# A change to a kernel

A Trainium2 kernel in Tile for eight cores. Each change is traced through the code before it is run; then its result is given, and at the end why.

## The inputs

From the reference program:

~~~python
kernel_name = 'mk_decoder_preln_d1_seqx_r8_3c7f6a'
~~~

The reference program's inputs, by name, type and shape, before any split over the cores:

~~~text
x: bfloat16 [64, 128, 128]
ctx_1024: bfloat16 [64, 77, 128]
L0_attn_Wq: bfloat16 [128, 128]
L0_attn_bq: bfloat16 [128]
L0_attn_Wk: bfloat16 [128, 128]
L0_attn_bk: bfloat16 [128]
L0_attn_Wv: bfloat16 [128, 128]
L0_attn_bv: bfloat16 [128]
L0_attn_Wo: bfloat16 [128, 128]
L0_attn_bo: bfloat16 [128]
L0_xattn_Wq: bfloat16 [16, 128, 8]
L0_xattn_bq: bfloat16 [16, 8]
L0_xattn_Wk: bfloat16 [16, 128, 8]
L0_xattn_bk: bfloat16 [16, 8]
L0_xattn_Wv: bfloat16 [16, 128, 8]
L0_xattn_bv: bfloat16 [16, 8]
L0_xattn_Wo: bfloat16 [128, 128]
L0_xattn_bo: bfloat16 [128]
L0_ffn_router_w: bfloat16 [128, 8]
L0_ffn_up_w: bfloat16 [7, 128, 512]
L0_ffn_gate_w: bfloat16 [7, 128, 512]
L0_ffn_down_w: bfloat16 [7, 512, 128]
L0_ffn_shared_up_w: bfloat16 [128, 512]
L0_ffn_shared_gate_w: bfloat16 [128, 512]
L0_ffn_shared_down_w: bfloat16 [512, 128]
~~~

## The kernel

This version passes the check below.

~~~python
import numpy as np
import ml_dtypes
import concourse.bass as bass
from concourse import mybir
from concourse.libnrt import get_dma_mask_from_physical, logical_to_physical_core_id, PhysicalAddress
BF = mybir.dt.bfloat16
F32 = mybir.dt.float32
ACT = mybir.ActivationFunctionType
OP = mybir.AluOpType
AX = mybir.AxisListType
PSUM = bass.MemoryType.PSUM
ALL = ("core_a", "core_b", "hbm")
NB, S, D, H, DH, T = 8, 128, 128, 16, 8, 77
NE, HID = 8, 512
SCALE = DH ** -0.5
def input_shard_spec():
    return {"x": (ALL, None, None), "ctx_1024": (ALL, None, None)}
def _consts():
    p = np.arange(128)
    d = p % 8
    ident = np.eye(128, dtype=np.float32)
    rot_t = np.zeros((128, 128), np.float32)
    for e in range(128):
        if e % 8 < 4:
            rot_t[e + 4, e] = -1.0
        else:
            rot_t[e - 4, e] = 1.0
    ones_m = np.zeros((128, 4, 32), np.float32)
    for j in range(4):
        ones_m[:, j, 8 * j:8 * j + 8] = 1.0
    ones_row = np.ones((128, 256), np.float32)
    cb = np.concatenate([ident, rot_t, ones_m.reshape(128, 128), ones_row], 1).astype(ml_dtypes.bfloat16)
    inv = 1.0 / 10000.0 ** ((d % 4).astype(np.float32) / 4.0)
    ang = inv[:, None].astype(np.float32) * np.arange(128, dtype=np.float32)[None, :]
    hm = np.stack([(p % 32) // 8 == j for j in range(4)], 1).astype(np.float32)
    cf = np.concatenate([np.cos(ang), np.sin(ang), hm], 1).astype(np.float32)
    return cb, cf
def kernel(tc, ins, outs):
    nc = tc.nc
    out = outs[0]
    cb_np, cf_np = _consts()
    cb_d = nc.inline_tensor(cb_np, name="cst_b")
    cf_d = nc.inline_tensor(cf_np, name="cst_f")
    from contextlib import ExitStack
    with ExitStack() as es:
        cp = es.enter_context(tc.tile_pool(name="const", bufs=1))
        wk = es.enter_context(tc.tile_pool(name="work", bufs=2))
        x_sb = cp.tile([128, NB, D], BF, name="x_sb")
        xr = ins["x"][:, :, :].rearrange("b s d -> s b d")
        cb = cp.tile([128, 640], BF, name="cb")
        cf = cp.tile([128, 260], F32, name="cf")
        wq = cp.tile([128, 4, 128], BF, name="wq")
        brow = cp.tile([1, 8, 128], BF, name="brow")
        ctx_sb = cp.tile([T, NB, D], BF, name="ctx_sb")
        xw = cp.tile([128, 4, 128], BF, name="xw")
        rw = cp.tile([128, NE], BF, name="rw")
        upw = cp.tile([128, NE, HID], BF, name="upw")
        gtw = cp.tile([128, NE, HID], BF, name="gtw")
        dnw = cp.tile([128, NE, 4, D], BF, name="dnw")
        def row(eng, i, ap):
            eng.dma_start(brow[:, i], ap.rearrange("(o d) -> o d", o=1))
        nc.sync.dma_start(x_sb[:, 0:2], xr[:, 0:2])
        nc.scalar.dma_start(cb[:], cb_d[:, :])
        nc.sync.dma_start(wq[:, 0], ins["L0_attn_Wq"][:, :])
        nc.sync.dma_start(wq[:, 1], ins["L0_attn_Wk"][:, :])
        row(nc.gpsimd, 0, ins["L0_attn_bq"][:])
        row(nc.gpsimd, 1, ins["L0_attn_bk"][:])
        nc.scalar.dma_start(cf[:], cf_d[:, :])
        nc.sync.dma_start(x_sb[:, 2:8], xr[:, 2:8])
        nc.sync.dma_start(wq[:, 2], ins["L0_attn_Wv"][:, :])
        nc.sync.dma_start(wq[:, 3], ins["L0_attn_Wo"][:, :])
        nc.scalar.preload_act_table_set("natural_log_exp_and_others")
        row(nc.sync, 2, ins["L0_attn_bv"][:])
        row(nc.sync, 3, ins["L0_attn_bo"][:])
        nc.sync.dma_start(ctx_sb[:], ins["ctx_1024"][:, :, :].rearrange("b s d -> s b d"))
        for i, n in enumerate(["Wk", "Wv", "Wq"]):
            nc.gpsimd.dma_start(xw[:, (i + 1) % 3].rearrange("d (h k) -> d h k", h=H), ins["L0_xattn_" + n][:, :, :].rearrange("h d k -> d h k"))
        for i, n in enumerate(["bq", "bk", "bv"]):
            row(nc.sync, 4 + i, ins["L0_xattn_" + n][:, :].rearrange("h k -> (h k)"))
        row(nc.sync, 7, ins["L0_xattn_bo"][:])
        nc.sync.dma_start(xw[:, 3], ins["L0_xattn_Wo"][:, :])
        nc.sync.dma_start(rw[:], ins["L0_ffn_router_w"][:, :])
        nc.sync.dma_start(gtw[:, 7], ins["L0_ffn_shared_gate_w"][:, :])
        nc.sync.dma_start(upw[:, 7], ins["L0_ffn_shared_up_w"][:, :])
        nc.sync.dma_start(dnw[:, 7], ins["L0_ffn_shared_down_w"][:, :].rearrange("(c h) d -> h c d", h=128))
        nc.sync.dma_start(gtw[:, 0:7], ins["L0_ffn_gate_w"][:, :, :].rearrange("e d h -> d e h"))
        nc.sync.dma_start(upw[:, 0:7], ins["L0_ffn_up_w"][:, :, :].rearrange("e d h -> d e h"))
        for e in range(7):
            nc.sync.dma_start(dnw[:, e], ins["L0_ffn_down_w"][e, :, :].rearrange("(c h) d -> h c d", h=128))
        ident, rot2, ones_r = cb[:, 0:128], cb[:, 0:256], cb[:, 384:512]
        rot_t = cb[:, 128:256]
        csT, hm = cf[:, 0:256].rearrange("p (z s) -> p z s", z=2), cf[:, 256:260]
        ones256 = cb[0:1, 384:640]
        wT = cp.tile([128, 6, 128], BF, name="wT")
        bcol = cp.tile([128, 8], F32, name="bcol")
        bcb = cp.tile([128, 6], BF, name="bcb")
        crow = cp.tile([1, 2, 128], BF, name="crow")
        rrow = cp.tile([1, 2, 128], BF, name="rrow")
        x1 = cp.tile([128, NB, D], F32, name="x1")
        x2 = cp.tile([128, NB, D], F32, name="x2")
        yT = cp.tile([128, 3, NB * S], BF, name="yT")
        vm = cp.tile([128, NB, H, 9], BF, name="vm")
        kT = cp.tile([128, NB * S], BF, name="kT")
        qbd = cp.tile([128, 2, 4, NB * S], BF, name="qbd")
        ctxT = cp.tile([128, NB * T], BF, name="ctxT")
        kxT = cp.tile([128, NB * T], BF, name="kxT")
        vx = cp.tile([T, NB, H, 9], BF, name="vx")
        eps = cp.tile([128, 1], F32, name="eps")
        nc.vector.memset(eps[:], 1e-5)
        nc.vector.memset(vm[:, :, :, 8:9], 1.0)
        nc.vector.memset(vx[:, :, :, 8:9], 1.0)
        stage = cp.tile([128, 8, NB * D], BF, name="stage")
        with tc.tile_pool(name="pt", bufs=2, space=PSUM) as pt, tc.tile_pool(name="spool", bufs=2, space=PSUM) as spool, \
                tc.tile_pool(name="opool", bufs=1, space=PSUM) as opool, tc.tile_pool(name="fpool", bufs=1, space=PSUM) as fpool, tc.tile_pool(name="ppool", bufs=4) as ppool:
            one11 = cb[0:1, 384:385]
            def bias_cols(ps, lo, idx):
                for i, bi in enumerate(idx):
                    nc.tensor.matmul(ps[:, lo + i:lo + i + 1], brow[:, bi], one11, start=True, stop=True)
            def wprep_qk():
                wps = pt.tile([128, 512], F32, name="wps", tag="pt")
                nc.tensor.matmul(wps[:, 0:256], wq[:, 0], rot2, start=True, stop=True)
                nc.vector.tensor_copy(wT[:, 0:2].rearrange("p a b -> p (a b)"), wps[:, 0:256])
                nc.tensor.matmul(wps[:, 256:512], wq[:, 1], rot2, start=True, stop=True)
                nc.scalar.copy(wT[:, 2:4].rearrange("p a b -> p (a b)"), wps[:, 256:512])
                bps = pt.tile([128, 512], F32, name="bps", tag="pt")
                bias_cols(bps, 0, [0, 1])
                nc.vector.tensor_copy(bcb[:, 0:2], bps[:, 0:2])
                for w in range(2):
                    nc.tensor.matmul(bps[0:1, 128 + 128 * w:256 + 128 * w], bcb[:, w:w + 1], rot_t, start=True, stop=True)
                nc.vector.tensor_copy(rrow[:].rearrange("p a b -> p (a b)"), bps[0:1, 128:384])
            def wprep_vo():
                wps = pt.tile([128, 512], F32, name="wps2", tag="pt")
                nc.tensor.matmul(wps[:, 0:128], wq[:, 2], ident, start=True, stop=True)
                nc.tensor.matmul(wps[:, 128:256], wq[:, 3], ident, start=True, stop=True)
                nc.scalar.copy(wT[:, 4:6].rearrange("p a b -> p (a b)"), wps[:, 0:256])
            def wprep_x():
                bps = pt.tile([128, 512], F32, name="bps2", tag="pt")
                bias_cols(bps, 0, [4, 5, 2, 6])
                nc.vector.tensor_copy(bcol[:, 4:6], bps[:, 0:2])
                nc.vector.tensor_copy(bcb[:, 4:6], bps[:, 2:4])
                nc.tensor.matmul(bps[0:1, 128:256], bcb[:, 4:5], wT[:, 5], start=True, stop=True)
                nc.tensor.matmul(bps[0:1, 256:384], bcb[:, 5:6], xw[:, 3], start=True, stop=True)
                nc.vector.tensor_tensor(crow[:, 0], bps[0:1, 128:256], brow[:, 3], op=OP.add)
                nc.vector.tensor_tensor(crow[:, 1], bps[0:1, 256:384], brow[:, 7], op=OP.add)
            def layernorm(src, p, ph, y=None):
                mv = wk.tile([128, 2, 2], F32, name="mv", bufs=4)
                st = wk.tile([128, 2, 6], F32, name="st", bufs=4)
                for i in range(2):
                    nc.vector.bn_stats(st[:, i], src[:, 2 * p + i])
                    nc.vector.bn_aggr(mv[:, i], st[:, i])
                lv = wk.tile([128, 2], F32, name="lv", bufs=4)
                nc.scalar.activation(lv[:], mv[:, :, 1], ACT.Ln, bias=eps[:])
                rstd = wk.tile([128, 2], F32, name="rstd", bufs=4)
                nc.scalar.activation(rstd[:], lv[:], ACT.Exp, scale=-0.5)
                if y is None:
                    y = wk.tile([128, 2, D], BF, name="y", bufs=3)
                for i in range(2):
                    nc.vector.tensor_scalar(y[:, i], src[:, 2 * p + i], mv[:, i, 0:1], rstd[:, i:i + 1], op0=OP.subtract, op1=OP.mult)
                tp = pt.tile([128, 512], BF, name="tp", tag="pt")
                for i in range(2):
                    nc.tensor.transpose(tp[:, i * 128:(i + 1) * 128], y[:, i], ident)
                nc.vector.tensor_copy(yT[:, ph, p * 256:(p + 1) * 256], tp[:, 0:256])
                return y
            def masks(ph, p, qr, npool):
                for j in range(4):
                    qo = qbd[:, ph, j, p * 256:(p + 1) * 256]
                    if j < npool:
                        nc.gpsimd.tensor_scalar(qo, qr[:], hm[:, j:j + 1], 1.0, op0=OP.mult, op1=OP.mult)
                    else:
                        nc.vector.tensor_scalar(qo, qr[:], hm[:, j:j + 1], None, op0=OP.mult)
            def prep(p):
                layernorm(x_sb, p, 0)
                ps = slice(p * 256, (p + 1) * 256)
                for w in range(2):
                    qp = pt.tile([128, 2, 256], F32, name="qp", tag="pt")
                    tt = wk.tile([128, 2, 256], BF, name="tt", bufs=4)
                    for z in range(2):
                        nc.tensor.matmul(qp[:, z], (brow if z == 0 else rrow)[:, w], ones256, start=True, stop=False)
                        nc.tensor.matmul(qp[:, z], wT[:, 2 * w + z], yT[:, 0, ps], start=False, stop=True)
                    nc.vector.tensor_tensor(tt[:].rearrange("p z (b s) -> p z b s", b=2), qp[:].rearrange("p z (b s) -> p z b s", b=2),
                                            csT.unsqueeze(2).to_broadcast([128, 2, 2, 128]), op=OP.mult)
                    if w == 0:
                        qr = wk.tile([128, 256], BF, name="qr", bufs=3)
                        nc.vector.tensor_tensor(qr[:], tt[:, 0], tt[:, 1], op=OP.add)
                        masks(0, p, qr, 0 if p == 0 else 1)
                    else:
                        nc.vector.tensor_tensor(kT[:, ps], tt[:, 0], tt[:, 1], op=OP.add)
            def prep_v(p):
                vp = pt.tile([128, 2, 128], F32, name="vp", tag="pt")
                for i in range(2):
                    nc.tensor.matmul(vp[:, i], yT[:, 0, (2 * p + i) * 128:(2 * p + i + 1) * 128], wT[:, 4], start=True, stop=True)
                nc.vector.tensor_copy(vm[:, 2 * p:2 * p + 2, :, 0:8].rearrange("p b h d -> p (b h) d"), vp[:].rearrange("p b (h d) -> p (b h) d", h=H))
            def xprep(p):
                layernorm(x1, p, 1)
                qp = pt.tile([128, 256], F32, name="xqp", tag="pt")
                nc.tensor.matmul(qp[:], xw[:, 0], yT[:, 1, p * 256:(p + 1) * 256], start=True, stop=True)
                qr = wk.tile([128, 256], BF, name="qr", bufs=3)
                nc.vector.tensor_scalar(qr[:], qp[:], bcol[:, 4:5], None, op0=OP.add)
                masks(1, p, qr, 1 if p == 0 else 4)
            def ctx_prep(g):
                tp = pt.tile([128, 512], BF, name="tp", tag="pt")
                for i in range(4):
                    nc.tensor.transpose(tp[:, i * 80:i * 80 + T], ctx_sb[:, g * 4 + i], ident[0:T, 0:T])
                nc.vector.tensor_copy(ctxT[:, g * 4 * T:(g + 1) * 4 * T].rearrange("p (b t) -> p b t", b=4), tp[:, 0:320].rearrange("p (b t) -> p b t", b=4)[:, :, 0:T])
                n4 = 4 * T
                kp = pt.tile([128, 512], F32, name="kp", tag="pt")
                nc.tensor.matmul(kp[:, 0:n4], xw[:, 1], ctxT[:, g * n4:(g + 1) * n4], start=True, stop=True)
                nc.vector.tensor_scalar(kxT[:, g * n4:(g + 1) * n4], kp[:, 0:n4], bcol[:, 5:6], None, op0=OP.add)
                vp = pt.tile([128, 4, 128], F32, name="vxp", tag="pt")
                for i in range(4):
                    b = g * 4 + i
                    nc.tensor.matmul(vp[0:T, i], ctxT[:, b * T:(b + 1) * T], xw[:, 2], start=True, stop=True)
                nc.vector.tensor_copy(vx[:, g * 4:(g + 1) * 4, :, 0:8].rearrange("p b h d -> p (b h) d"), vp[0:T].rearrange("p b (h d) -> p (b h) d", h=H))
            cfg = [(kT, vm, 128, 5, x_sb, x1), (kxT, vx, T, 3, x1, x2)]
            ols = {}
            def core(p, ph):
                kt, vt, nk = cfg[ph][:3]
                ol = opool.tile([128, 2, H, 9], F32, name="ol")
                ols[p, ph] = ol
                for bi in range(2):
                    b = 2 * p + bi
                    pb = ppool.tile([128, H, 128], BF, name="pb")
                    for hf in range(2):
                        sp = spool.tile([128, 2, 4, 128], F32, name="sp")
                        for gg in range(2):
                            g = 2 * hf + gg
                            nc.tensor.matmul(sp[0:nk, gg], kt[32 * g:32 * g + 32, b * nk:(b + 1) * nk],
                                             qbd[32 * g:32 * g + 32, ph, :, b * 128:(b + 1) * 128], start=True, stop=True)
                        pq = pb[0:nk, 8 * hf:8 * hf + 8]
                        nc.scalar.activation(pq.rearrange("p h q -> p (h q)"), sp[0:nk].rearrange("p a h q -> p (a h q)"), ACT.Exp, scale=SCALE)
                        if ph == 0:
                            nc.gpsimd.affine_select(pq, pq, pattern=[[0, 8], [1, 128]], compare_op=OP.is_ge, fill=0.0, base=0, channel_multiplier=-1)
                    for h in range(H):
                        nc.tensor.matmul(ol[:, bi, h], pb[0:nk, h], vt[:, b, h], start=True, stop=True)
            def fin_att(p, ph):
                ol = ols[p, ph]
                wo = wT[:, 5] if ph == 0 else xw[:, 3]
                res, dst = cfg[ph][4:]
                rl = wk.tile([128, 2, H], F32, name="rl", bufs=3)
                nc.vector.reciprocal(rl[:], ol[:, :, :, 8])
                on = wk.tile([128, 2, H, 8], BF, name="on", bufs=3)
                nc.vector.tensor_tensor(on[:], ol[:, :, :, 0:8], rl[:].unsqueeze(3).to_broadcast([128, 2, H, 8]), op=OP.mult)
                fp = fpool.tile([128, 512], F32, name="fp")
                tp = fp[:, 0:128].bitcast(BF)
                yp = fp[:, 128:384].rearrange("p (b d) -> p b d", b=2)
                for bi in range(2):
                    nc.tensor.transpose(tp[:, bi * 128:(bi + 1) * 128], on[:, bi].rearrange("p h d -> p (h d)"), ident)
                oT = wk.tile([128, 256], BF, name="oT", bufs=3)
                nc.vector.tensor_copy(oT[:], tp[:, 0:256])
                for bi in range(2):
                    nc.tensor.matmul(yp[:, bi], oT[:, bi * 128:(bi + 1) * 128], wo, start=True, stop=False)
                    nc.tensor.matmul(yp[:, bi], ones_r[0:1, :], crow[:, ph], start=False, stop=True)
                nc.vector.tensor_tensor(dst[:, 2 * p:2 * p + 2], yp, res[:, 2 * p:2 * p + 2], op=OP.add)
            wprep_qk()
            prep(0)
            wprep_vo()
            prep_v(0)
            prep(1)
            prep_v(1)
            core(0, 0)
            prep(2)
            wprep_x()
            fin_att(0, 0)
            prep_v(2)
            core(1, 0)
            prep(3)
            fin_att(1, 0)
            prep_v(3)
            xprep(0)
            core(2, 0)
            ctx_prep(0)
            fin_att(2, 0)
            xprep(1)
            core(3, 0)
            core(0, 1)
            ctx_prep(1)
            fin_att(3, 0)
            xprep(2)
            fin_att(0, 1)
            core(1, 1)
            xprep(3)
            fin_att(1, 1)
            core(2, 1)
            fin_att(2, 1)
            core(3, 1)
            fin_att(3, 1)
            yx = cp.tile([128, NE, NB * S], BF, name="yx")
            nc.gpsimd.memset(stage[:].rearrange("p r f -> p (r f)").bitcast(F32), 0.0)
            for g in range(2):
                y = wk.tile([128, 4, D], BF, name="y4")
                layernorm(x2, 2 * g, 2, y[:, 0:2])
                layernorm(x2, 2 * g + 1, 2, y[:, 2:4])
                gs = slice(g * 512, (g + 1) * 512)
                lp = pt.tile([128, 4, NE], F32, name="lp", tag="pt")
                for i in range(4):
                    b = g * 4 + i
                    nc.tensor.matmul(lp[:, i], yT[:, 2, b * 128:(b + 1) * 128], rw[:], start=True, stop=True)
                mx = wk.tile([128, 4], F32, name="mx")
                nc.vector.tensor_reduce(mx[:], lp[:], axis=AX.X, op=OP.max)
                lm = wk.tile([128, 4, NE], F32, name="lm")
                nc.vector.tensor_tensor(lm[:], lp[:], mx[:].unsqueeze(2).to_broadcast([128, 4, NE]), op=OP.subtract)
                ex = wk.tile([128, 4, NE], F32, name="ex")
                nc.scalar.activation(ex[:], lm[:], ACT.Exp)
                sm = wk.tile([128, 4], F32, name="sm")
                nc.vector.tensor_reduce(sm[:], ex[:], axis=AX.X, op=OP.add)
                pr = wk.tile([128, 4], F32, name="pr")
                nc.vector.reciprocal(pr[:], sm[:])
                oh = wk.tile([128, 4, NE], F32, name="oh")
                nc.vector.tensor_single_scalar(oh[:], lm[:], 0.0, op=OP.is_ge)
                mk = wk.tile([128, 4, NE], F32, name="mk")
                nc.vector.tensor_tensor(mk[:], oh[:], pr[:].unsqueeze(2).to_broadcast([128, 4, NE]), op=OP.mult)
                for e in range(7):
                    ys = wk.tile([128, 4, D], BF, name="ys")
                    for i in range(4):
                        nc.gpsimd.tensor_scalar(ys[:, i], y[:, i], mk[:, i, e:e + 1], 2.0, op0=OP.mult, op1=OP.mult)
                    tp = pt.tile([128, 512], BF, name="tp", tag="pt")
                    for i in range(4):
                        nc.tensor.transpose(tp[:, i * 128:(i + 1) * 128], ys[:, i], ident)
                    nc.vector.tensor_copy(yx[:, e, gs], tp[:])
        fin = cp.tile([128, NB, D], BF, name="fin")
        with tc.tile_pool(name="pg", bufs=2, space=PSUM) as pg, tc.tile_pool(name="pa", bufs=1, space=PSUM) as pa, tc.tile_pool(name="hp", bufs=6) as hp:
            for g in range(2):
                gs = slice(g * 512, (g + 1) * 512)
                acc = pa.tile([128, 4, 128], F32, name=f"acc{g}")
                order = [7, 0, 1, 2, 3, 4, 5, 6]
                for n, e in enumerate(order):
                    hs = []
                    for c in range(4):
                        gp = pg.tile([128, 512], F32, name="gp")
                        up = pg.tile([128, 512], F32, name="up")
                        nc.tensor.matmul(gp[:], gtw[:, e, c * 128:(c + 1) * 128], yT[:, 2, gs], start=True, stop=True)
                        nc.tensor.matmul(up[:], upw[:, e, c * 128:(c + 1) * 128], (yT[:, 2] if e == 7 else yx[:, e])[:, gs], start=True, stop=True)
                        sg = hp.tile([128, 512], BF, name="sg")
                        nc.scalar.activation(sg[:], gp[:], ACT.Silu)
                        hd = hp.tile([128, 512], BF, name="hd")
                        nc.vector.tensor_tensor(hd[:], up[:], sg[:], op=OP.mult)
                        hs.append(hd)
                    for i in range(4):
                        for c in range(4):
                            nc.tensor.matmul(acc[:, i], hs[c][:, i * 128:(i + 1) * 128], dnw[:, e, c], start=(n == 0 and c == 0 and i == 0), stop=(n == 7 and c == 3), skip_group_check=True)
                nc.vector.tensor_tensor(fin[:, g * 4:(g + 1) * 4], acc[:], x2[:, g * 4:(g + 1) * 4], op=OP.add)
        with tc.collective(replica_groups=[list(range(8))], shared_outs=[stage[:]], sems=1) as cc:
            (recv,) = cc.sems
            for arm in tc.SwitchCoreId([mybir.EngineType.Pool], n=128):
                rank = arm.logical % 8
                base = arm.logical - rank
                tgt = logical_to_physical_core_id(base, arm.node_id_4)
                if rank == 0:
                    tot = 0
                    for r in range(1, 8):
                        src = logical_to_physical_core_id(base + r, arm.node_id_4)
                        tot += bin(get_dma_mask_from_physical(src, tgt)).count("1")
                    cc.wait_entry_barrier(synchronizes=[stage[:]])
                    cc.wait_inc(recv, tot, acquire=[stage[:]])
                else:
                    ta = PhysicalAddress.from_phys(tgt)
                    cc.remote_dma(stage[:, rank], fin[:].rearrange("p b d -> p (b d)"), remote_sem=recv, pid=ta.pnc, routing_id=ta.rid,
                                  dma_engine_mask=get_dma_mask_from_physical(int(arm) % 128, tgt))
        ov = out[:, :, :].rearrange("(r b) s d -> s r b d", r=8)
        nc.sync.dma_start(ov[:, 0], fin[:])
        nc.sync.dma_start(ov[:, 1:8], stage[:, 1:8].rearrange("p r (b d) -> p r b d", b=NB))
~~~

## The check

Each version is built for the chip and then run in the instruction-level simulator with its race detector on. The run must end, and the outputs must be finite and agree with the reference within bounds. A version can fail by a data race, a semaphore race, a deadlock, NaN or inf, wrong values, a read of memory that it has not written, or a refusal by the build. The simulator fills memory that was never written with NaN and refuses most reads of bytes that still belong to an earlier tile. Tile gives a tile its slot at its first write; tiles of one tag take their slots in the order in which the code first writes them, while other ready work may be reordered; a deadlock over slots is found when the kernel is built.

## Change 1, to the kernel above

~~~diff
--- before.py
+++ after.py
@@ -90,12 +90,14 @@
         ident, rot2, ones_r = cb[:, 0:128], cb[:, 0:256], cb[:, 384:512]
         rot_t = cb[:, 128:256]
         csT, hm = cf[:, 0:256].rearrange("p (z s) -> p z s", z=2), cf[:, 256:260]
-        ones256 = cb[0:1, 384:640]
+        ones256 = cb[:, 384:640]
         wT = cp.tile([128, 6, 128], BF, name="wT")
         bcol = cp.tile([128, 8], F32, name="bcol")
         bcb = cp.tile([128, 6], BF, name="bcb")
-        crow = cp.tile([1, 2, 128], BF, name="crow")
-        rrow = cp.tile([1, 2, 128], BF, name="rrow")
+        crow = cp.tile([128, 2, 128], BF, name="crow")
+        rrow = cp.tile([128, 4, 128], BF, name="rrow")
+        nc.gpsimd.memset(crow[:], 0.0)
+        nc.gpsimd.memset(rrow[:], 0.0)
         x1 = cp.tile([128, NB, D], F32, name="x1")
         x2 = cp.tile([128, NB, D], F32, name="x2")
         yT = cp.tile([128, 3, NB * S], BF, name="yT")
@@ -127,7 +129,8 @@
                 nc.vector.tensor_copy(bcb[:, 0:2], bps[:, 0:2])
                 for w in range(2):
                     nc.tensor.matmul(bps[0:1, 128 + 128 * w:256 + 128 * w], bcb[:, w:w + 1], rot_t, start=True, stop=True)
-                nc.vector.tensor_copy(rrow[:].rearrange("p a b -> p (a b)"), bps[0:1, 128:384])
+                nc.vector.tensor_copy(rrow[0:1, 0:2].rearrange("p a b -> p (a b)"), bps[0:1, 128:384])
+                nc.vector.tensor_copy(rrow[0:1, 2:4].rearrange("p a b -> p (a b)"), brow[:, 0:2].rearrange("p a b -> p (a b)"))
             def wprep_vo():
                 wps = pt.tile([128, 512], F32, name="wps2", tag="pt")
                 nc.tensor.matmul(wps[:, 0:128], wq[:, 2], ident, start=True, stop=True)
@@ -140,8 +143,8 @@
                 nc.vector.tensor_copy(bcb[:, 4:6], bps[:, 2:4])
                 nc.tensor.matmul(bps[0:1, 128:256], bcb[:, 4:5], wT[:, 5], start=True, stop=True)
                 nc.tensor.matmul(bps[0:1, 256:384], bcb[:, 5:6], xw[:, 3], start=True, stop=True)
-                nc.vector.tensor_tensor(crow[:, 0], bps[0:1, 128:256], brow[:, 3], op=OP.add)
-                nc.vector.tensor_tensor(crow[:, 1], bps[0:1, 256:384], brow[:, 7], op=OP.add)
+                nc.vector.tensor_tensor(crow[0:1, 0], bps[0:1, 128:256], brow[:, 3], op=OP.add)
+                nc.vector.tensor_tensor(crow[0:1, 1], bps[0:1, 256:384], brow[:, 7], op=OP.add)
             def layernorm(src, p, ph, y=None):
                 mv = wk.tile([128, 2, 2], F32, name="mv", bufs=4)
                 st = wk.tile([128, 2, 6], F32, name="st", bufs=4)
@@ -175,14 +178,14 @@
                     qp = pt.tile([128, 2, 256], F32, name="qp", tag="pt")
                     tt = wk.tile([128, 2, 256], BF, name="tt", bufs=4)
                     for z in range(2):
-                        nc.tensor.matmul(qp[:, z], (brow if z == 0 else rrow)[:, w], ones256, start=True, stop=False)
+                        nc.tensor.matmul(qp[:, z], rrow[:, w if z else 2 + w], ones256, start=True, stop=False)
                         nc.tensor.matmul(qp[:, z], wT[:, 2 * w + z], yT[:, 0, ps], start=False, stop=True)
                     nc.vector.tensor_tensor(tt[:].rearrange("p z (b s) -> p z b s", b=2), qp[:].rearrange("p z (b s) -> p z b s", b=2),
                                             csT.unsqueeze(2).to_broadcast([128, 2, 2, 128]), op=OP.mult)
                     if w == 0:
                         qr = wk.tile([128, 256], BF, name="qr", bufs=3)
                         nc.vector.tensor_tensor(qr[:], tt[:, 0], tt[:, 1], op=OP.add)
-                        masks(0, p, qr, 0 if p == 0 else 1)
+                        masks(0, p, qr, 0)
                     else:
                         nc.vector.tensor_tensor(kT[:, ps], tt[:, 0], tt[:, 1], op=OP.add)
             def prep_v(p):
@@ -196,7 +199,7 @@
                 nc.tensor.matmul(qp[:], xw[:, 0], yT[:, 1, p * 256:(p + 1) * 256], start=True, stop=True)
                 qr = wk.tile([128, 256], BF, name="qr", bufs=3)
                 nc.vector.tensor_scalar(qr[:], qp[:], bcol[:, 4:5], None, op0=OP.add)
-                masks(1, p, qr, 1 if p == 0 else 4)
+                masks(1, p, qr, 0 if p == 0 else 2)
             def ctx_prep(g):
                 tp = pt.tile([128, 512], BF, name="tp", tag="pt")
                 for i in range(4):
@@ -249,40 +252,40 @@
                 nc.vector.tensor_copy(oT[:], tp[:, 0:256])
                 for bi in range(2):
                     nc.tensor.matmul(yp[:, bi], oT[:, bi * 128:(bi + 1) * 128], wo, start=True, stop=False)
-                    nc.tensor.matmul(yp[:, bi], ones_r[0:1, :], crow[:, ph], start=False, stop=True)
+                    nc.tensor.matmul(yp[:, bi], ones_r, crow[:, ph], start=False, stop=True)
                 nc.vector.tensor_tensor(dst[:, 2 * p:2 * p + 2], yp, res[:, 2 * p:2 * p + 2], op=OP.add)
             wprep_qk()
             prep(0)
+            core(0, 0)
             wprep_vo()
             prep_v(0)
             prep(1)
             prep_v(1)
-            core(0, 0)
+            core(1, 0)
             prep(2)
             wprep_x()
             fin_att(0, 0)
             prep_v(2)
-            core(1, 0)
+            core(2, 0)
             prep(3)
             fin_att(1, 0)
             prep_v(3)
+            core(3, 0)
             xprep(0)
-            core(2, 0)
             ctx_prep(0)
+            core(0, 1)
             fin_att(2, 0)
             xprep(1)
-            core(3, 0)
-            core(0, 1)
+            core(1, 1)
             ctx_prep(1)
             fin_att(3, 0)
             xprep(2)
             fin_att(0, 1)
-            core(1, 1)
+            core(2, 1)
             xprep(3)
             fin_att(1, 1)
-            core(2, 1)
+            core(3, 1)
             fin_att(2, 1)
-            core(3, 1)
             fin_att(3, 1)
             yx = cp.tile([128, NE, NB * S], BF, name="yx")
             nc.gpsimd.memset(stage[:].rearrange("p r f -> p (r f)").bitcast(F32), 0.0)
~~~

### Trace

1. The diff, hunk by hunk.
- Constants: `ones256` becomes `cb[:, 384:640]` (128 rows). `crow` becomes [128, 2, 128] and `rrow` [128, 4, 128], both zeroed by `nc.gpsimd.memset`.
- `wprep_qk`: `rrow[0:1, 0:2]` receives the rotated biases and `rrow[0:1, 2:4]` a copy of `brow[:, 0:2]`.
- `wprep_x`: `crow` is written through `crow[0:1, 0]` and `crow[0:1, 1]`.
- `prep`: the bias matmul reads `rrow[:, w if z else 2 + w]` against the 128-row `ones256`; its mask count for GpSimd becomes 0.
- `xprep`: mask counts become 0 or 2.
- `fin_att`: the bias matmul becomes `ones_r` against `crow[:, ph]`, K=128.
- Call order: every `core` call moves earlier. This touches `vm`, `kT`, `qbd`, `kxT`, `vx`, and the tags `ol`, `pb`, `sp`.

2. Are the widened operands fully written and arithmetically the same? `ones_row = np.ones((128, 256))` occupies columns 384 to 639 of `cb` (128+128+128, then 256), so all 128 rows hold 1.0. Rows 1 to 127 of `rrow` and `crow` are zeroed by the memsets, which precede the row-0 writes in the code, so Tile orders that overlap. The K=128 sum is 1·bias plus 127 zeros, the old K=1 product.

3. Are the `rrow` indices right? For z=0, w=0,1 the read is `rrow[:, 2]` and `rrow[:, 3]`, the copies of `brow[:, 0]` and `brow[:, 1]`. For z=1 it is `rrow[:, 0]` and `rrow[:, 1]`, filled from `bps[0:1, 128:384]`, two 128-column rotated biases. Shapes are [128, 128] stationary and [128, 256] moving, giving `qp[:, z]`. `wprep_qk()` runs before `prep(0)`, so both writers precede.

4. Are the new operands legal? The memsets write SBUF from GpSimd. The copy from `brow` runs on VectorE, SBUF to SBUF, both starting at partition 0. The two `tensor_tensor` adds have one PSUM and one SBUF input. GpSimd's mask operations read `qr` and `hm` in SBUF. No GpSimd operand is in PSUM. The growth is 512 bytes per partition for `rrow` at most beyond its old width (512 to 1024 bytes); `crow` stays at 512. No space sum is needed.

5. Do the mask counts still cover all j? The loop runs j=0..3 and picks GpSimd for `j < npool`, else VectorE; both multiply by `hm[:, j:j + 1]`. With 0 or 2, every slice of `qbd` is still written.

6. Now the call order, phase 0. What does `core(0, 0)` read, and who wrote it? The new sequence is `wprep_qk()`, `prep(0)`, `core(0, 0)`, `wprep_vo()`, `prep_v(0)`. With p=0, b=0 and 1. The score matmuls read `kT[.., 0:128]` and `kT[.., 128:256]` plus the matching `qbd` columns; `prep(0)` wrote columns 0:256 of both. The scores and `pb` are therefore sound.

7. The second half of `core(0, 0)` is `nc.tensor.matmul(ol[:, bi, h], pb[0:nk, h], vt[:, b, h], start=True, stop=True)`, with `vt` = `vm`. For b=0, h=0 the moving operand is `vm[:, 0, 0]`, [128, 9]. Column 8 was written by `nc.vector.memset(vm[:, :, :, 8:9], 1.0)`. Columns 0:8 have one writer: the `tensor_copy` into `vm[:, 2 * p:2 * p + 2, :, 0:8]` in `prep_v(p)`. For p=0 that is `prep_v(0)`, which the code now writes after `core(0, 0)`.

8. Could reordering rescue this by running `prep_v(0)` first? Tile derives dependences from the order in which code accesses a tile. The `core(0, 0)` read comes first, so the later copy becomes a write after a read and must wait for those matmuls. There is no read-after-write edge to the copy. Nothing else writes those bytes: `vm` is a bufs=1 tile of its own, never loaded by DMA. All 32 matmuls (2 batches, 16 heads) thus take 8 never-written columns of 9, on every schedule.

9. What follows from it? The memory holds NaN there, so `ol[:, bi, h, 0:8]` would be NaN, then `on`, then `x1` for batches 0 and 1. Column 8, the softmax denominator, stays finite. The values cannot be finite and merely wrong.

10. The other moved calls. `core(1, 0)` follows `prep(1)` and `prep_v(1)`; `core(2, 0)` follows `prep_v(2)`; `core(3, 0)` follows `prep_v(3)`. `core(0, 1)` and `core(1, 1)` need `xprep(0)`, `xprep(1)` and `ctx_prep(0)` (batches 0 to 3), all earlier. `core(2, 1)` and `core(3, 1)` follow `ctx_prep(1)` and their `xprep`. So only p=0 in phase 0 is out of order.

11. Can the single `ol` slot deadlock? Now `core(1, 0)` comes before `fin_att(0, 0)`, and `core(3, 0)` and `core(0, 1)` before `fin_att(2, 0)`. Each needs the preceding `fin_att`, which needs only its own `ol`, `fp`, `crow`, residual and weights. `fin_att(2, 0)` does not depend on `ol(3, 0)`. The four `pb` slots hold two cores' tiles; a third waits on the first's release, which `fin_att` enables. `xprep(1)` needs `fin_att(1, 0)`, earlier in the `ol` chain. No cycle shows, given that ready work may pass the blocked matmuls.

12. The certain fault is the read of `vm[:, 0:2, :, 0:8]` before any write, first met at the `ol` matmuls of `core(0, 0)`. The race and deadlock questions close without a finding. The forecast is a failure by reading never-written memory; NaN in `ol` is its direct symptom and the nearest alternative label.

Verdict before the run: it reads memory that it has not written, or goes out of bounds (chance of passing: 2 in 100).

### Result

The version read memory that it had not written, or went out of bounds.

~~~text
concourse.bass_interp.WorkerFailure: Worker process crashed during simulation: 1 (exit code 1), 2 (exit code 1), 3 (exit code 1), 4 (exit code 1), 5 (exit code 1), 6 (exit code 1), 7 (exit code 1), 8 (exit code 1)
Worker 1 raised RuntimeError: Attempt to read data for sbuf tensor vm_156 (id: 25) accessed memory that's partially uninitialized
(The other workers' errors are in this exception's `raised`, and on stderr.)
~~~

## Trying a fix

Steps 7 and 8 found this fault: the message's sbuf tensor `vm_156` is the `vm` that `core(0, 0)` reads before `prep_v(0)` fills columns 0:8. The repair must put that call after `prep_v(0)`, keeping it ahead of `prep(1)`.

~~~diff
--- before.py
+++ after.py
@@ -257,7 +257,7 @@
             wprep_qk()
             prep(0)
-            core(0, 0)
             wprep_vo()
             prep_v(0)
+            core(0, 0)
             prep(1)
             prep_v(1)
~~~

`prep_v(0)` now writes `vm` for batches 0 and 1 before the `ol` matmuls read it, and `wprep_vo()` supplies its weights first. No tile grows. The remaining risk is a slot deadlock: `core(1, 0)` still precedes `fin_att(0, 0)` with one `ol` slot. That finish, its `crow` and the `pt` tiles before it need nothing from the second `ol`, so a pass is likely. Chance of passing: 92 in 100.

The patched version passed the check.

The pass confirms that `core(0, 0)` after `prep_v(0)` satisfies the check and that there is no slot deadlock; the patched version was not run on a chip. It cures the fault, giving up the place of `core(0, 0)` ahead of `wprep_vo()` and `prep_v(0)`. "The repair must put that call after `prep_v(0)`" is too strong: only its `ol` matmuls need to follow, and they could be split off.

## Why change 1 failed

The rule is that every byte a matmul reads needs a writer earlier in code order, because Tile takes dependences from that order. It comes from the stated check, which refuses a read of memory never written. Before the change `core(0, 0)` stood after both `prep_v(0)` and `prep_v(1)`.

A chip would be harmed too, by the code: the matmuls would take whatever SBUF held as values of batches 0 and 1, and those results reach `x1`. That is not run.

The trace in hindsight. The forecast of the failure was right, and steps 7 and 8 decided it. The result settles that this read fails before any NaN is reported.

Step 11 is false in part: "The four `pb` slots hold two cores' tiles; a third waits on the first's release, which `fin_att` enables." The last reader of `pb` is the `ol` matmul inside `core`, so that matmul releases the slot, and for `core(0, 0)` it waits for no `fin_att`; a `fin_att` only frees `ol` for the next core, whose own `ol` matmuls can then run and release its `pb` tiles. The no-deadlock finding held as far as slots go: such a deadlock is found when the kernel is built, the failing version got past the build, and the patched version, with the other calls where the change put them, ran to the end. The finding leans on "given that ready work may pass the blocked matmuls".

To carry over. When a call is moved earlier, list every tile its whole body reads, the last matmuls included, and check that each byte range has its writer earlier in code order; a memset of one column does not cover the rest.
